# Spectral graph filter and GCN layer, each with residual and LayerNorm

A Trainium2 kernel in raw Bass, and a series of changes to it. Each change is traced through the code, then its result is given.

The kernel makes three passes over the 32 row tiles of a 4096 by 4096 matrix: `adj` first, then `adj_t` twice, with the last eight tiles loaded in the second pass kept in `raw` for the third. The sync engine fills eight `raw` slots, the scalar engine rounds each half tile into one of four `high` slots, and the vector engine writes the remainder into one of two `low` slots. The gpsimd engine splits the stationary `nodes` tiles the same way into four slots, and the tensor engine sums three products per half tile into four of the eight PSUM banks, adding 1 to `products_done` per half. At the end of a pass the scalar engine evacuates each bank, the tensor engine turns it back (in the third pass by multiplying with `w_t_sb`), and the vector, gpsimd and scalar engines do the scaling, residuals and normalisation. Running semaphore counts that are never reset order the engines.

## The reference

~~~python
import numpy as np
import jax
import jax.numpy as jnp
def _softmax(x, axis=-1):
    return jax.nn.softmax(x, axis=axis)
def _gelu(x):
    return jax.nn.gelu(x, approximate=True)
def _silu(x):
    return jax.nn.silu(x)
def _sigmoid(x):
    return jax.nn.sigmoid(x)
def _layernorm(x, axis=-1, eps=1e-05):
    m = jnp.mean(x, axis=axis, keepdims=True)
    v = jnp.var(x, axis=axis, keepdims=True)
    return (x - m) / jnp.sqrt(v + eps)
def _scatter_add(tgt, idx, src, axis=0):
    return tgt.at[idx].add(src)
def _segment_sum(src, seg, n):
    return jax.ops.segment_sum(src, seg, n)
kernel_name = 'mk_adj_resnorm_d2_adj_r2_0d8848'
def setup_inputs(seed: int=0):
    np.random.seed(seed)
    _w = jnp.asarray
    def _rec_inputs():
        import jax
        import jax.numpy as jnp
        _gk = jax.random.key(seed)
        x = -0.0005207 + 1.001 * jax.random.normal(jax.random.fold_in(_gk, 1), (4096, 128), jnp.float32)
        _a = jax.random.bernoulli(jax.random.fold_in(_gk, 2), 0.00195312, (4096, 4096))
        _a = jnp.logical_or(_a, jnp.swapaxes(_a, -1, -2))
        _a = jnp.logical_or(_a, jnp.eye(4096, dtype=bool))
        _af = _a.astype(jnp.float32)
        _af = _af * jax.random.uniform(jax.random.fold_in(_gk, 3), (4096, 4096), jnp.float32, 0.05, 5.41998)
        adj = _af
        return (x, adj)
    x, adj = _rec_inputs()
    def _L0_gnn_setup():
        import jax, jax.numpy as jnp
        import numpy as np
        N = 4096
        C = 128
        key = jax.random.key(seed)
        k1, k2, k3 = jax.random.split(key, 3)
        x = jax.random.normal(k1, (N, C), dtype=jnp.float32)
        evals = jax.random.uniform(k2, (N,), dtype=jnp.float32)
        evecs = jax.random.normal(k3, (N, N), dtype=jnp.float32)
        t = jnp.ones((1,), dtype=jnp.float32)
        return {'x': x, 'evals': evals, 'evecs': evecs, 't': t}
    _L0_gnn_all = _L0_gnn_setup()
    _L0_gnn_in = {k: v for k, v in _L0_gnn_all.items() if k in ('evals', 't')}
    del _L0_gnn_all
    def _L1_gnn_setup():
        import jax, jax.numpy as jnp
        import numpy as np
        N = 4096
        F_IN = 128
        F_OUT = 128
        key = jax.random.key(seed)
        k1, k2, k3, k4 = jax.random.split(key, 4)
        x = jax.random.normal(k1, (N, F_IN), dtype=jnp.float32)
        adj = jax.random.uniform(k2, (N, N), dtype=jnp.float32)
        bound = 1.0 / np.sqrt(F_IN)
        W = jax.random.uniform(k3, (F_OUT, F_IN), minval=-bound, maxval=bound, dtype=jnp.float32)
        b = jax.random.uniform(k4, (F_OUT,), minval=-bound, maxval=bound, dtype=jnp.float32)
        return {'x': x, 'adj': adj, 'W': W, 'b': b}
    _L1_gnn_all = _L1_gnn_setup()
    _L1_gnn_in = {k: v for k, v in _L1_gnn_all.items() if k in ('W', 'b')}
    del _L1_gnn_all
    return {'x': x, 'adj': adj, 'L0_gnn_evals': _L0_gnn_in['evals'], 'L0_gnn_t': _L0_gnn_in['t'], 'L1_gnn_W': _L1_gnn_in['W'], 'L1_gnn_b': _L1_gnn_in['b']}
def reference(x, adj, L0_gnn_evals, L0_gnn_t, L1_gnn_W, L1_gnn_b):
    import jax
    import jax.numpy as jnp
    def _L0_gnn_ref(x, evals, evecs, t):
        import jax, jax.numpy as jnp
        import numpy as np
        N = 4096
        C = 128
        t_eff = jnp.clip(t[0], 1e-08, None)
        x_spec = jnp.einsum('nk,nc->kc', evecs, x)
        coefs = jnp.exp(-evals * t_eff)[:, None]
        out = jnp.einsum('nk,kc->nc', evecs, coefs * x_spec)
        return out
    def _L1_gnn_ref(x, adj, W, b):
        import jax, jax.numpy as jnp
        import numpy as np
        N = 4096
        F_IN = 128
        F_OUT = 128
        rowsum = adj.sum(axis=1)
        d_inv_sqrt = jnp.power(rowsum, -0.5)
        d_inv_sqrt = jnp.where(jnp.isinf(d_inv_sqrt), 0.0, d_inv_sqrt)
        adj_norm = d_inv_sqrt[:, None] * adj * d_inv_sqrt[None, :]
        h = adj_norm @ x
        return h @ W.T + b
    x = _layernorm(x + _L0_gnn_ref(x, L0_gnn_evals, adj, L0_gnn_t), axis=-1)
    x = _layernorm(x + _L1_gnn_ref(x, adj, L1_gnn_W, L1_gnn_b), axis=-1)
    return x
_drawn_inputs = setup_inputs
def setup_inputs(seed=0):
    import zlib
    import numpy as np
    out = dict(_drawn_inputs(seed))
    spreads = {}
    factors = {}
    for name, (base, spread) in spreads.items():
        noise = np.random.default_rng([zlib.crc32(name.encode()), seed]).standard_normal(out[name].shape)
        drawn = base * np.exp(spread * noise) if base else spread * noise
        out[name] = jnp.asarray(drawn.astype(out[name].dtype))
    for name, factor in factors.items():
        out[name] = (out[name] * factor).astype(out[name].dtype)
    return out
~~~

## The kernel

This version passes the check below.

~~~python
import concourse.bass as bass
from concourse import mybir
from contextlib import ExitStack
def spectral_gcn_kernel(
    nc: bass.Bass,
    x: bass.AP,
    adj: bass.AP,
    adj_t: bass.AP,
    evals: bass.AP,
    t: bass.AP,
    w_t: bass.AP,
    b: bass.AP,
    out: bass.AP,
):
    fp32 = mybir.dt.float32
    fp32r = mybir.dt.float32r
    ALU = mybir.AluOpType
    ACT = mybir.ActivationFunctionType
    P = nc.NUM_PARTITIONS
    N, C = x.shape
    TILES = N // P
    BANKS = 8
    BANK = N // BANKS
    GROUP = BANK // P
    GROUPS = TILES // GROUP
    RAW = 8
    ROUNDS = TILES // RAW
    HALVES = 2
    HALF = N // HALVES
    HALF_BANKS = BANKS // HALVES
    UNITS = TILES * HALVES
    HIGHS = 4
    LOWS = 2
    STAT = GROUP
    X_AT = 3
    EVAC = 2
    NORMS = 4
    EARLY = 2 * RAW
    TURN_LAG = 2
    SPLITS_AT = (3, 7)
    EPS = 1e-5
    x_v = x.rearrange("(t p) c -> p t c", p=P)
    out_v = out.rearrange("(t p) c -> p t c", p=P)
    ctx = ExitStack()
    with ctx:
        def sb(name, shape, dt=fp32):
            return ctx.enter_context(nc.sbuf_tensor(name, shape, dt))
        def sem(name):
            return ctx.enter_context(nc.semaphore(name))
        raw = [sb(f"raw{s}", [P, N]) for s in range(RAW)]
        high = [sb(f"high{s}", [P, HALF], fp32r) for s in range(HIGHS)]
        low = [sb(f"low{s}", [P, HALF], fp32r) for s in range(LOWS)]
        stat_row = [sb(f"stat_row{s}", [P, C]) for s in range(2)]
        stat_high = [sb(f"stat_high{s}", [P, C], fp32r) for s in range(STAT)]
        stat_low = [sb(f"stat_low{s}", [P, C], fp32r) for s in range(STAT)]
        nodes = sb("nodes", [P, TILES, C])
        evac = [sb(f"evac{s}", [P, BANK]) for s in range(EVAC)]
        identity = sb("identity", [P, P])
        w_t_sb = sb("w_t_sb", [C, C])
        bias_row = sb("bias_row", [P, C])
        evals_sb = sb("evals_sb", [P, TILES])
        t_sb = sb("t_sb", [P, 1])
        t_eff = sb("t_eff", [P, 1])
        decay = sb("decay", [P, TILES])
        coefs = sb("coefs", [P, TILES])
        row_parts = sb("row_parts", [P, TILES, HALVES])
        row_sum = sb("row_sum", [P, TILES])
        row_zero = sb("row_zero", [P, TILES])
        row_safe = sb("row_safe", [P, TILES])
        row_keep = sb("row_keep", [P, TILES])
        row_pow = sb("row_pow", [P, TILES])
        d_inv = sb("d_inv", [P, TILES])
        minus_half = sb("minus_half", [P, TILES])
        stats = sb("stats", [P, NORMS, GROUP, 6])
        moments = sb("moments", [P, NORMS, GROUP, 2])
        minus_mean = sb("minus_mean", [P, NORMS, GROUP])
        var_eps = sb("var_eps", [P, NORMS, GROUP])
        rstd = sb("rstd", [P, NORMS, GROUP])
        shift = sb("shift", [P, NORMS, GROUP])
        psum = [ctx.enter_context(nc.psum_tensor(f"bank{k}", [P, BANK], fp32)) for k in range(BANKS)]
        x_loaded = sem("x_loaded")
        x_rest_loaded = sem("x_rest_loaded")
        x_back = [sem(f"x_back{s}") for s in range(2)]
        small_loaded = sem("small_loaded")
        weights_loaded = sem("weights_loaded")
        raw_loaded = [[sem(f"raw_loaded{s}_{h}") for h in range(HALVES)] for s in range(RAW)]
        high_ready = sem("high_ready")
        low_ready = sem("low_ready")
        stat_ready = sem("stat_ready")
        products_done = sem("products_done")
        constants_ready = sem("constants_ready")
        decay_step = sem("decay_step")
        coefs_ready = sem("coefs_ready")
        bank_done = sem("bank_done")
        evacuated = sem("evacuated")
        turned = sem("turned")
        bank_read = sem("bank_read")
        row_step = sem("row_step")
        row_pow_ready = sem("row_pow_ready")
        d_inv_ready = sem("d_inv_ready")
        norm_step = sem("norm_step")
        var_ready = sem("var_ready")
        rstd_ready = sem("rstd_ready")
        normed = sem("normed")
        bias_added = sem("bias_added")
        result_ready = sem("result_ready")
        stored = sem("stored")
        block = ctx.enter_context(nc.Block())
        def first_tile(pas):
            return RAW if pas == 1 else 0
        def turn_order(pas):
            first = first_tile(pas + 1) // GROUP
            return [first] + [k for k in range(BANKS) if k != first]
        def tiles_of(k):
            return slice(k * GROUP, (k + 1) * GROUP)
        def loop(engine, start, end, tiles, body):
            with engine.Fori(start, end) as i:
                for m in range(tiles):
                    body(i, m, i * tiles + m)
        def peeled(start, end, tiles, body):
            for j in range(start, end):
                body(j // tiles, j % tiles, j)
        @block.sync
        def _(sp):
            def load(source, pas, m, j, row):
                for h in range(HALVES):
                    if not (pas == 0 and isinstance(j, int)):
                        sp.wait_ge(low_ready, (j + (pas * TILES - RAW)) * HALVES + h + 1)
                    cols = slice(h * HALF, (h + 1) * HALF)
                    sp.dma_start(raw[m][:, cols], source[bass.ds(row, P), cols]).then_inc(raw_loaded[m][h], 16)
            sp.dma_start(nodes[:, tiles_of(0), :], x_v[:, tiles_of(0), :]).then_inc(x_loaded, 16)
            peeled(0, X_AT, RAW, lambda i, m, j: load(adj, 0, m, j, j * P))
            sp.dma_start(nodes[:, GROUP:TILES, :], x_v[:, GROUP:TILES, :]).then_inc(x_rest_loaded, 16)
            peeled(X_AT, RAW, RAW, lambda i, m, j: load(adj, 0, m, j, j * P))
            loop(sp, 1, ROUNDS, RAW, lambda i, m, j: load(adj, 0, m, j, j * P))
            loop(sp, 0, ROUNDS - 1, RAW, lambda i, m, j: load(adj_t, 1, m, j, (j + RAW) * P))
            for m in range(RAW):
                load(adj_t, 1, m, TILES - RAW + m, m * P)
            sp.wait_ge(stat_ready, 2 * TILES)
            retained = slice(0, RAW)
            sp.dma_start(nodes[:, retained, :], x_v[:, retained, :]).then_inc(x_back[0], 16)
            sp.dma_start(nodes[:, RAW:TILES, :], x_v[:, RAW:TILES, :]).then_inc(x_back[1], 16)
            loop(sp, 1, ROUNDS, RAW, lambda i, m, j: load(adj_t, 2, m, j, j * P))
            for k in range(BANKS):
                sp.wait_ge(result_ready, k + 1)
                sp.dma_start(out_v[:, tiles_of(k), :], nodes[:, tiles_of(k), :]).then_inc(stored, 16)
            sp.wait_ge(stored, 16 * BANKS)
        @block.scalar
        def _(act):
            act.dma_start(evals_sb[:, :], evals).then_inc(small_loaded, 16)
            act.dma_start(t_sb[:, :], t.partition_broadcast(P)).then_inc(small_loaded, 16)
            act.dma_start(w_t_sb[:, :], w_t).then_inc(weights_loaded, 16)
            act.dma_start(bias_row[:, :], b.partition_broadcast(P)).then_inc(weights_loaded, 16)
            act.wait_ge(decay_step, 2)
            act.activation(coefs[:, :], decay[:, :], ACT.Exp).then_inc(coefs_ready, 1)
            def split_high(pas, i, m, j, halves=range(HALVES)):
                very_first = pas == 0 and isinstance(j, int)
                filled = (1, 1 + ROUNDS, 2 * ROUNDS)[pas] + i
                for h in halves:
                    act.wait_ge(raw_loaded[m][h], 16 * filled)
                    slot = (m * HALVES + h) % HIGHS
                    u = (j + pas * TILES) * HALVES + h
                    if not (very_first and u < HIGHS):
                        act.wait_ge(products_done, u - (HIGHS - 1))
                    piece = raw[m][:, h * HALF:(h + 1) * HALF]
                    if pas == 0:
                        act.activation(high[slot][:, :], piece, ACT.Copy,
                                       accum_out=row_parts[:, bass.ds(j, 1), h]).then_inc(high_ready, 1)
                    else:
                        act.activation(high[slot][:, :], piece, ACT.Copy).then_inc(high_ready, 1)
            def evacuate(pas):
                for n, k in enumerate(turn_order(pas)):
                    c = pas * BANKS + n
                    h, behind = divmod(n, HALF_BANKS)
                    if behind == HALF_BANKS - 1:
                        act.wait_ge(products_done, (pas + 1) * UNITS - HALVES + h + 1)
                    else:
                        act.wait_ge(bank_done, (pas * HALVES + h) * (HALF_BANKS - 1) + behind + 1)
                    if c >= EVAC:
                        act.wait_ge(turned, c - EVAC + 1)
                    act.activation(evac[c % EVAC][:, :], psum[k][:, :], ACT.Copy).then_inc(evacuated, 1)
            def normalise(c, k):
                act.wait_ge(rstd_ready, c + 1)
                for m in range(GROUP):
                    rows = nodes[:, k * GROUP + m, :]
                    last = act.activation(rows, rows, ACT.Identity, bias=shift[:, c % NORMS, m:m + 1],
                                          scale=rstd[:, c % NORMS, m:m + 1])
                return last
            peeled(0, RAW, RAW, lambda i, m, j: split_high(0, i, m, j))
            loop(act, 1, ROUNDS, RAW, lambda i, m, j: split_high(0, i, m, j))
            split_high(1, 0, 0, 0, halves=[0])
            evacuate(0)
            split_high(1, 0, 0, 0, halves=[1])
            peeled(1, RAW, RAW, lambda i, m, j: split_high(1, i, m, j))
            loop(act, 1, ROUNDS, RAW, lambda i, m, j: split_high(1, i, m, j))
            split_high(2, 0, 0, 0, halves=[0])
            evacuate(1)
            split_high(2, 0, 0, 0, halves=[1])
            for j in range(1, EARLY):
                split_high(2, j // RAW, j % RAW, j)
                k, rest = divmod(j, 2)
                if rest == 0 and k < BANKS:
                    normalise(k, k).then_inc(normed, 1)
            loop(act, EARLY // RAW, ROUNDS, RAW, lambda i, m, j: split_high(2, i, m, j))
            evacuate(2)
            for k in range(BANKS):
                normalise(BANKS + k, k).then_inc(result_ready, 1)
        @block.tensor
        def _(pe):
            def product(k, stationary, part, start=False, stop=False):
                cols = slice((k % HALF_BANKS) * BANK, (k % HALF_BANKS + 1) * BANK)
                return pe.matmul(psum[k][:, :], stationary[:, :], part[:, cols], start=start, stop=stop)
            def products(pas, m, j, first=False):
                pe.wait_ge(stat_ready, j + (pas * TILES + 1))
                for h in range(HALVES):
                    u = (j + pas * TILES) * HALVES + h
                    high_slot, low_slot = (m * HALVES + h) % HIGHS, (m * HALVES + h) % LOWS
                    banks = range(h * HALF_BANKS, (h + 1) * HALF_BANKS)
                    if first and pas:
                        pe.wait_ge(bank_read, (pas - 1) * BANKS + (h + 1) * HALF_BANKS)
                    pe.wait_ge(high_ready, u + 1)
                    for k in banks:
                        product(k, stat_low[m], high[high_slot], start=first)
                    for k in banks:
                        product(k, stat_high[m], high[high_slot])
                    pe.wait_ge(low_ready, u + 1)
                    for k in banks:
                        mm = product(k, stat_high[m], low[low_slot])
                    mm.then_inc(products_done, 1)
            def turn(pas, n):
                k, c = turn_order(pas)[n], pas * BANKS + n
                pe.wait_ge(evacuated, c + 1)
                for m in range(GROUP):
                    cols = slice(m * P, (m + 1) * P)
                    if pas < 2:
                        mm = pe.transpose(psum[k][:, cols], evac[c % EVAC][:, cols], identity[:, :])
                    else:
                        mm = pe.matmul(psum[k][:, cols], evac[c % EVAC][:, cols], w_t_sb[:, :],
                                       start=True, stop=True)
                mm.then_inc(turned, 1)
            def last_products(pas):
                m = GROUP - 1
                pe.wait_ge(stat_ready, (pas + 1) * TILES)
                for n, k in enumerate(turn_order(pas)):
                    h = n // HALF_BANKS
                    high_slot, low_slot = (m * HALVES + h) % HIGHS, (m * HALVES + h) % LOWS
                    u = (pas + 1) * UNITS - HALVES + h
                    if n % HALF_BANKS == 0:
                        pe.wait_ge(high_ready, u + 1)
                    product(k, stat_low[m], high[high_slot])
                    product(k, stat_high[m], high[high_slot])
                    if n % HALF_BANKS == 0:
                        pe.wait_ge(low_ready, u + 1)
                    mm = product(k, stat_high[m], low[low_slot], stop=True)
                    mm.then_inc(products_done if n % HALF_BANKS == HALF_BANKS - 1 else bank_done, 1)
                    if n >= TURN_LAG:
                        turn(pas, n - TURN_LAG)
                for n in range(BANKS - TURN_LAG, BANKS):
                    turn(pas, n)
            pe.wait_ge(constants_ready, 3)
            for pas in range(3):
                if pas == 2:
                    pe.wait_ge(weights_loaded, 32)
                peeled(0, GROUP, GROUP, lambda i, m, j: products(pas, m, j, first=(j == 0)))
                loop(pe, 1, GROUPS - 1, GROUP, lambda i, m, j: products(pas, m, j))
                peeled(TILES - GROUP, TILES - 1, GROUP, lambda i, m, j: products(pas, m, j))
                last_products(pas)
        @block.gpsimd
        def _(pool):
            pool.memset(minus_half[:, :], -0.5).then_inc(constants_ready, 1)
            pool.memset(identity[:, :], 0.0).then_inc(constants_ready, 1)
            pool.wait_ge(constants_ready, 2)
            pool.affine_select(out=identity[:, :], in_=identity[:, :], compare_op=ALU.not_equal, fill=1.0,
                               base=0, pattern=[[-1, P]], channel_multiplier=1)\
                .then_inc(constants_ready, 1)
            def split_stationary(pas, m, j):
                q = j + pas * TILES
                tile = j + first_tile(pas)
                if isinstance(tile, int):
                    tile %= TILES
                rows = nodes[:, bass.ds(tile, 1), :]
                flat = rows.rearrange("p a c -> p (a c)")
                pool.wait_ge(x_loaded, 16)
                if not (isinstance(j, int) and q < STAT):
                    pool.wait_ge(products_done, (q - (STAT - 1)) * HALVES)
                if pas == 2:
                    pool.tensor_tensor(stat_row[m % 2][:, :].unsqueeze(1), rows,
                                       d_inv[:, bass.ds(tile, 1)].unsqueeze(2).broadcast_to([P, 1, C]), ALU.mult)
                    pool.drain()
                    flat = stat_row[m % 2][:, :]
                pool.tensor_copy(stat_high[m][:, :], flat)
                pool.drain()
                pool.tensor_tensor(stat_low[m][:, :], flat, stat_high[m][:, :].bitcast(fp32), ALU.subtract)\
                    .then_inc(stat_ready, 1)
            def rstds(c):
                n = c % NORMS
                pool.wait_ge(var_ready, c + 1)
                if c - NORMS >= BANKS:
                    pool.wait_ge(result_ready, c - NORMS - BANKS + 1)
                elif c >= NORMS:
                    pool.wait_ge(normed, c - NORMS + 1)
                pool.tensor_scalar(minus_mean[:, n, :], moments[:, n, :, 0], -1.0, None, ALU.mult)
                pool.tensor_scalar(var_eps[:, n, :], moments[:, n, :, 1], EPS, None, ALU.add)
                pool.drain()
                pool.tensor_tensor(rstd[:, n, :], var_eps[:, n, :], minus_half[:, 0:GROUP], ALU.pow)
                pool.drain()
                pool.tensor_tensor(shift[:, n, :], minus_mean[:, n, :], rstd[:, n, :], ALU.mult)\
                    .then_inc(rstd_ready, 1)
            def add_bias(group):
                pool.drain()
                rows = nodes[:, bass.ds(group * GROUP, GROUP), :]
                pool.tensor_tensor(rows, rows, bias_row[:, :].unsqueeze(1).broadcast_to([P, GROUP, C]), ALU.add)\
                    .then_inc(bias_added, 1)
            pool.wait_ge(x_loaded, 16)
            peeled(0, GROUP, GROUP, lambda i, m, j: split_stationary(0, m, j))
            pool.wait_ge(x_rest_loaded, 16)
            loop(pool, 1, GROUPS, GROUP, lambda i, m, j: split_stationary(0, m, j))
            pool.wait_ge(bank_read, 1)
            peeled(0, GROUP, GROUP, lambda i, m, j: split_stationary(1, m, j))
            pool.wait_ge(bank_read, BANKS)
            loop(pool, 1, GROUPS - RAW // GROUP, GROUP, lambda i, m, j: split_stationary(1, m, j))
            pool.wait_ge(row_step, 4)
            pool.tensor_tensor(row_pow[:, :], row_safe[:, :], minus_half[:, :], ALU.pow).then_inc(row_pow_ready, 1)
            peeled(TILES - RAW, TILES, GROUP, lambda i, m, j: split_stationary(1, m, j))
            pool.wait_ge(d_inv_ready, 1)
            rstds(0)
            for j in range(EARLY):
                if j % GROUP == 0:
                    pool.wait_ge(normed, j // GROUP + 1)
                split_stationary(2, j % GROUP, j)
                k, rest = divmod(j, 2)
                if rest and k < BANKS and k:
                    rstds(k)
                if j % GROUP == GROUP - 1:
                    if j < GROUP:
                        pool.wait_ge(weights_loaded, 32)
                    add_bias(j // GROUP)
            pool.wait_ge(normed, BANKS)
            with pool.Fori(EARLY // GROUP, GROUPS) as i:
                for m in range(GROUP):
                    split_stationary(2, m, i * GROUP + m)
                add_bias(i)
            for k in range(BANKS):
                rstds(BANKS + k)
        @block.vector
        def _(dve):
            dve.wait_ge(small_loaded, 32)
            dve.tensor_scalar(t_eff[:, :], t_sb[:, :], 1e-8, -1.0, ALU.max, ALU.mult).then_inc(decay_step, 1)
            dve.wait_ge(decay_step, 1)
            dve.tensor_scalar(decay[:, :], evals_sb[:, :], t_eff[:, 0:1], None, ALU.mult).then_inc(decay_step, 1)
            def split_low(pas, m, j, h):
                u = (j + pas * TILES) * HALVES + h
                high_slot, low_slot = (m * HALVES + h) % HIGHS, (m * HALVES + h) % LOWS
                dve.wait_ge(high_ready, u + 1)
                if not (isinstance(j, int) and u < LOWS):
                    dve.wait_ge(products_done, u - (LOWS - 1))
                dve.tensor_tensor(low[low_slot][:, :], raw[m][:, h * HALF:(h + 1) * HALF],
                                  high[high_slot][:, :].bitcast(fp32), ALU.subtract).then_inc(low_ready, 1)
            def split_tile(pas, m, j):
                for h in range(HALVES):
                    split_low(pas, m, j, h)
            steps = [0]
            def step_done(instruction):
                instruction.then_inc(norm_step, 1)
                steps[0] += 1
                dve.wait_ge(norm_step, steps[0])
            def row_stats(c, rows):
                s = c % NORMS
                if c >= NORMS:
                    dve.wait_ge(rstd_ready, c - NORMS + 1)
                for m in range(GROUP):
                    last = dve.bn_stats(stats[:, s, m, :], rows[:, m, :])
                step_done(last)
                for m in range(GROUP):
                    last = dve.bn_aggr(moments[:, s, m, :], stats[:, s, m, :])
                last.then_inc(var_ready, 1)
            def bank(k):
                return psum[k][:, :].rearrange("p (m c) -> p m c", m=GROUP)
            def node_rows(k):
                return nodes[:, tiles_of(k), :]
            peeled(0, RAW, RAW, lambda i, m, j: split_tile(0, m, j))
            loop(dve, 1, ROUNDS, RAW, lambda i, m, j: split_tile(0, m, j))
            dve.wait_ge(coefs_ready, 1)
            dve.wait_ge(stat_ready, TILES)
            for n, k in enumerate(turn_order(0)):
                dve.wait_ge(turned, n + 1)
                dve.tensor_tensor(node_rows(k), bank(k),
                                  coefs[:, tiles_of(k)].unsqueeze(2).broadcast_to([P, GROUP, C]), ALU.mult)\
                    .then_inc(bank_read, 1)
                if n in SPLITS_AT:
                    split_low(1, 0, 0, SPLITS_AT.index(n))
            peeled(1, RAW, RAW, lambda i, m, j: split_tile(1, m, j))
            dve.tensor_tensor(row_sum[:, :], row_parts[:, :, 0], row_parts[:, :, 1], ALU.add).then_inc(row_step, 1)
            dve.wait_ge(row_step, 1)
            dve.tensor_scalar(row_zero[:, :], row_sum[:, :], 0.0, None, ALU.is_equal).then_inc(row_step, 1)
            dve.tensor_scalar(row_keep[:, :], row_sum[:, :], 0.0, None, ALU.not_equal).then_inc(row_step, 1)
            dve.wait_ge(row_step, 3)
            dve.tensor_tensor(row_safe[:, :], row_sum[:, :], row_zero[:, :], ALU.add).then_inc(row_step, 1)
            loop(dve, 1, ROUNDS, RAW, lambda i, m, j: split_tile(1, m, j))
            dve.wait_ge(row_pow_ready, 1)
            dve.tensor_tensor(d_inv[:, :], row_pow[:, :], row_keep[:, :], ALU.mult).then_inc(d_inv_ready, 1)
            dve.wait_ge(x_back[0], 16)
            for n, k in enumerate(turn_order(1)):
                if n == RAW // GROUP:
                    dve.wait_ge(x_back[1], 16)
                dve.wait_ge(turned, BANKS + n + 1)
                dve.tensor_tensor(node_rows(k), bank(k), node_rows(k), ALU.add).then_inc(bank_read, 1)
                if n == 0:
                    dve.wait_ge(bank_read, BANKS + 1)
                    row_stats(0, node_rows(0))
                if n == 2:
                    dve.wait_ge(rstd_ready, 1)
                    for m in range(GROUP):
                        last = dve.tensor_scalar(nodes[:, m, :], nodes[:, m, :], rstd[:, 0, m:m + 1],
                                                 shift[:, 0, m:m + 1], ALU.mult, ALU.add)
                    last.then_inc(normed, 1)
                if n in SPLITS_AT:
                    split_low(2, 0, 0, SPLITS_AT.index(n))
            dve.wait_ge(bank_read, 2 * BANKS)
            for j in range(1, EARLY):
                split_low(2, j % RAW, j, 0)
                k, rest = divmod(j + 1, 2)
                if rest == 0 and k < BANKS:
                    row_stats(k, node_rows(k))
                split_low(2, j % RAW, j, 1)
            loop(dve, EARLY // RAW, ROUNDS, RAW, lambda i, m, j: split_tile(2, m, j))
            dve.wait_ge(bias_added, BANKS)
            for k in range(BANKS):
                dve.wait_ge(turned, 2 * BANKS + k + 1)
                for m in range(GROUP):
                    tile = k * GROUP + m
                    last = dve.scalar_tensor_tensor(out=nodes[:, tile, :], in0=bank(k)[:, m, :],
                                                    scalar=d_inv[:, tile:tile + 1], in1=nodes[:, tile, :],
                                                    op0=ALU.mult, op1=ALU.add)
                step_done(last)
                row_stats(BANKS + k, node_rows(k))
def kernel(**inputs):
    import numpy as _np
    import concourse.bacc as _bacc
    from concourse import mybir as _mybir
    from concourse.bass_utils import run_bass_kernel_spmd as _run
    x, adj = _np.asarray(inputs["x"]), _np.asarray(inputs["adj"])
    n, c = x.shape
    partitions = 128
    laid_out = {
        "x": x,
        "adj": adj,
        "adj_t": adj.T,
        "evals": _np.asarray(inputs["L0_gnn_evals"]).reshape(n // partitions, partitions).T,
        "t": _np.asarray(inputs["L0_gnn_t"]),
        "w_t": _np.asarray(inputs["L1_gnn_W"]).T,
        "b": _np.asarray(inputs["L1_gnn_b"]),
    }
    nc = _bacc.Bacc("TRN2", target_bir_lowering=False, num_devices=1)
    arrays, args = {}, []
    for name, a in laid_out.items():
        a = _np.ascontiguousarray(a)
        arrays[f"in_{name}_dram"] = a
        args.append(nc.dram_tensor(f"in_{name}_dram", a.shape, _mybir.dt.from_np(a.dtype), kind="ExternalInput").ap())
    args.append(nc.dram_tensor("out_0_dram", (n, c), _mybir.dt.float32, kind="ExternalOutput").ap())
    spectral_gcn_kernel(nc, *args)
    r = _run(nc, [arrays], core_ids=[0])
    return r.results[0]["out_0_dram"]
~~~

## The check

Each version is built for the chip and then run in the instruction-level simulator with its race detector on. The run must end, and the outputs must be finite and agree with the reference within bounds. A version can fail by a data race (a PSUM bank conflict among them), a semaphore race, a deadlock, NaN or inf, wrong values, a read of memory that it has not written, or a refusal by the build. The simulator fills memory that was never written with NaN and refuses most reads of bytes that still belong to an earlier tile.

## Change 1, to the kernel above

~~~diff
--- before.py
+++ after.py
@@ -324,19 +324,21 @@
             peeled(TILES - RAW, TILES, GROUP, lambda i, m, j: split_stationary(1, m, j))
             pool.wait_ge(d_inv_ready, 1)
             rstds(0)
-            for j in range(EARLY):
-                if j % GROUP == 0:
-                    pool.wait_ge(normed, j // GROUP + 1)
-                split_stationary(2, j % GROUP, j)
-                k, rest = divmod(j, 2)
-                if rest and k < BANKS and k:
-                    rstds(k)
-                if j % GROUP == GROUP - 1:
-                    if j < GROUP:
-                        pool.wait_ge(weights_loaded, 32)
-                    add_bias(j // GROUP)
-            pool.wait_ge(normed, BANKS)
-            with pool.Fori(EARLY // GROUP, GROUPS) as i:
+            pool.wait_ge(normed, 1)
+            peeled(0, GROUP, GROUP, lambda i, m, j: split_stationary(2, m, j))
+            pool.wait_ge(weights_loaded, 32)
+            add_bias(0)
+            for k in range(1, BANKS):
+                rstds(k)
+                pool.wait_ge(normed, k + 1)
+                tile = k + GROUP - 1
+                split_stationary(2, tile % GROUP, tile)
+                if tile % GROUP == GROUP - 1:
+                    add_bias(tile // GROUP)
+            start = (BANKS + GROUP - 1) // GROUP
+            peeled(BANKS + GROUP - 1, (start + 1) * GROUP, GROUP, lambda i, m, j: split_stationary(2, m, j))
+            add_bias(start)
+            with pool.Fori(start + 1, GROUPS) as i:
                 for m in range(GROUP):
                     split_stationary(2, m, i * GROUP + m)
                 add_bias(i)
~~~

The change reorders the gpsimd block's third pass so that each `rstds(k)` is followed by a wait on `normed` and one `split_stationary`. Two things are to be checked: whether `var_ready` can reach `k + 1` with only the tiles through `k + 2` split, given the `products_done` waits in `split_low`, and whether every tile is split once, after its normalisation and before its `add_bias`.

`row_stats(k)` stands on the vector engine after `split_low` of tile 2k - 1, half 0. That split has `u` = (2k + 63) * 2 and waits for `products_done` at `u` - 1 = 4k + 125. The third pass starts from 128, so tile 2k - 2 must already be multiplied in its first half, and therefore split. Before `rstds(k)` the gpsimd engine has split tiles 0 to k + 2. The need 2k - 2 <= k + 2 holds for k up to 4.

At k = 5 tiles 0 to 7 are split, `stat_ready` is 72 and `products_done` stops at 144. The gpsimd engine waits in `rstds(5)` for `var_ready` 6, which stands at 5. The vector engine, at tile 9, half 0, needs `products_done` 145 before `row_stats(5)`. The tensor engine needs `stat_ready` 73 for tile 8, which the gpsimd engine splits only after `rstds(5)`. The circle is closed.

The tile list itself is complete: 0 to 3, then 4 to 10, then 11, then 12 to 31, each behind its `normed` count and before its `add_bias`. The loop stops before it gets through that list.

Verdict: it deadlocks.

Result: the version deadlocked.

~~~text
DeadlockException: Deadlock detected!
simulate(): machine quiescent with 15 timeline(s) still parked — deadlock:
  Core 0: DVE waits for PE, PE waits for PL, PL waits for DVE.
  The program has branches, so an instruction said to be still to come may never run.
  Core 0: DVE is stuck at I-3904 (TensorTensor, kernel.py:359): products_done (Sem125) is 144 and must be >= 145. PE I-
~~~

## Change 2, to the kernel above

~~~diff
--- before.py
+++ after.py
@@ -365,9 +365,7 @@
                 steps[0] += 1
                 dve.wait_ge(norm_step, steps[0])
             def row_stats(c, rows):
-                s = c % NORMS
-                if c >= NORMS:
-                    dve.wait_ge(rstd_ready, c - NORMS + 1)
+                s = c % 2
                 for m in range(GROUP):
                     last = dve.bn_stats(stats[:, s, m, :], rows[:, m, :])
                 step_done(last)
~~~

The change makes `row_stats` alternate between two slots of `stats` and `moments` instead of `NORMS`, and removes its wait on `rstd_ready`. Two things are to be checked: whether `rstds(c)` reads the `moments` slot that `row_stats(c)` wrote, and whether a slot of `moments` is rewritten only after `rstds` has read its earlier contents.

`rstds(c)` keeps `n = c % NORMS` with `NORMS` = 4 and reads `moments[:, n, :, 0]` and `moments[:, n, :, 1]`. `row_stats(c)` now writes slot `c % 2`. The two agree for c = 0 and 1. For c = 2 the vector engine writes slot 0, and its last `bn_aggr` raises `var_ready` to 3. That releases `rstds(2)` in the gpsimd engine's third-pass loop, and its first `tensor_scalar` reads slot 2. Since `c % 2` is only 0 or 1, no instruction ever writes slots 2 and 3, so this reads memory never written.

Rewrites for c below 8 are ordered. `row_stats(k)` follows a split that needs tile 2k - 2 from the gpsimd engine, and `rstds(k - 2)`, with its drains, stands before that tile. In the closing loop the order is gone: `row_stats(10)` stands behind a wait for `turned` but behind nothing from `rstds(8)`, and both touch slot 0. That race is a second fault, but it lies after all of the third pass's splits, so the unwritten read in `rstds(2)` comes first.

Verdict: it reads memory that it has not written, or goes out of bounds.

Result: the version read memory that it had not written, or went out of bounds.

~~~text
RuntimeError: Attempt to read data for sbuf tensor moments (id: 50) accessed memory that's uninitialized
~~~

## Change 3, to the kernel above

~~~diff
--- before.py
+++ after.py
@@ -188,14 +188,12 @@
                 return last
             peeled(0, RAW, RAW, lambda i, m, j: split_high(0, i, m, j))
             loop(act, 1, ROUNDS, RAW, lambda i, m, j: split_high(0, i, m, j))
-            split_high(1, 0, 0, 0, halves=[0])
+            split_high(1, 0, 0, 0)
             evacuate(0)
-            split_high(1, 0, 0, 0, halves=[1])
             peeled(1, RAW, RAW, lambda i, m, j: split_high(1, i, m, j))
             loop(act, 1, ROUNDS, RAW, lambda i, m, j: split_high(1, i, m, j))
-            split_high(2, 0, 0, 0, halves=[0])
+            split_high(2, 0, 0, 0)
             evacuate(1)
-            split_high(2, 0, 0, 0, halves=[1])
             for j in range(1, EARLY):
                 split_high(2, j // RAW, j % RAW, j)
                 k, rest = divmod(j, 2)
~~~

The change has the scalar engine split both halves of the next pass's first tile before `evacuate`, instead of one half on each side of it. Two things are to be checked: whether the second half's `products_done` wait can be met before any bank of the finished pass is evacuated, and whether its `high` slot has no reader left in `last_products` or `split_low`.

In the second pass tile 0 has `u` = 64 and 65, and `split_high` waits for `products_done` at `u - (HIGHS - 1)`, which is 61 and 62. The tensor engine sends tiles 0 to 30 of the first pass through `products`, two increments each, so 62 is reached before `last_products` begins. Only `turn`, inside `last_products`, waits on `evacuated`. In the third pass the waits are 125 and 126, and tile 30 of the second pass brings the count to 126. All four waits are met with no bank of the finished pass evacuated. The loads of the two second halves wait for `low_ready` 50 and 98, counts reached well inside the finished pass.

Half 1 goes to `high[1]`, last filled for `u` = 61, which is tile 30, half 1. Its matmuls precede the one carrying increment 62, and the Trainium skill's TensorE page states that matmuls complete in program order. Before that increment the tensor engine waited for `low_ready` 62, so `split_low` had also finished reading the slot. `last_products` uses `m` = 3, hence `high` slots 2 and 3 only. `evacuate` adds nothing to `high_ready`, so counts 65 and 66 still mean the same two halves to their readers.

Verdict: it passes the check.

Result: the version passed the check.
